# A change to a kernel

A Trainium2 kernel in raw Bass. Each change is traced through the code before it is run; then its result is given, and at the end why.

## The inputs

From the reference program:

~~~python
kernel_name = 'mk_adaln_d1_jaxref_r4_df1b01'
~~~

The reference program's inputs, by name, type and shape:

~~~text
L0_attn_x: float32 [4, 2048, 512]
L0_attn_Wqkv: float32 [1536, 512]
L0_attn_bqkv: float32 [1536]
L0_attn_Wo: float32 [512, 512]
L0_attn_bo: float32 [512]
L0_ffn_gate_weight: float32 [128, 512]
L0_ffn_gate_up_proj: float32 [48, 384, 512]
L0_ffn_down_proj: float32 [48, 512, 192]
L0_ffn_old_to_new: int32 [128]
L0_c: float32 [4, 512]
L0_wmod: float32 [512, 3072]
~~~

## The kernel

This version passes the check below. Parts that the changes do not touch are left out, as marked.

~~~python
from contextlib import ExitStack
import numpy as np
import concourse.bass as bass
from concourse import mybir
F32 = mybir.dt.float32
F32R = mybir.dt.float32r
BF16 = mybir.dt.bfloat16
I32 = mybir.dt.int32
ALU = mybir.AluOpType
ACT = mybir.ActivationFunctionType
AX = mybir.AxisListType
P = 128
NB, T, C, H, HD = 4, 2048, 512, 16, 32
KT = C // P
CH = 512
NCH = T // CH
TPC = CH // P
NT = T // P
GH = P // HD
NG = H // GH
NTOK = NB * T
NOLD, NEW, TOPK = 128, 48, 8
# ... lines 23 to 36 left out
KEPT = 753
K_U, K_ONE, K_MT = KEPT, KEPT + 128, KEPT + 256
NK = 1265
ONE = 1
# ... lines 41 to 67 left out
def plan():
    tiles = [(qb, c, min(CH, (qb + 1) * P - c * CH)) for qb in range(NT) for c in range(qb // TPC + 1)]
    units = [(j, kb) for j in range(NCH) for kb in range(0, TPC * (j + 1), 2)]
    return tiles, units
# ... lines 72 to 84 stand in the diff
    def parts(j, ct):
        return [("turn", j, ct), ("upper", j, ct), ("lower", j, ct)]
    spread = [[] for _ in range(NCK)]
    spread[3] = tiles(0)
    spread[6], spread[7] = tiles(1)[:4], tiles(1)[4:]
    spread[8] = [("most", 0, 0), ("row", 0, 0), ("negated", 0, 0)]
    for i, step in enumerate(tiles(2)):
# ... lines 92 to 109 left out
def stream():
    closing = [[] for _ in range(NU * H + 16)]
    beside = [[] for _ in range(NU * H)]
# ... lines 113 to 115 left out
    for hh in range(1, H):
        at = NU * (hh - 1) + TILES_FROM
        for i in range(NTILE):
            beside[at + i * NU // NTILE].append(("max", hh, i))
            if i in (FIRST_HALF - 1, NTILE - 1):
                half, n = int(i >= FIRST_HALF), at + i * NU // NTILE
                beside[n + 1].append(("most", hh, half))
                beside[n + 2].insert(0, ("row", hh, half))
# ... lines 124 to 150 stand in the diff
FIRST = [step for step in STEPS if step[0] in ("turn", "proj", "vproj")]
N_USE, N_ROW, N_DVE, N_FIRST, N_V = len(USES), 2 * H, len(EMPTIED), len(FIRST), NT
# ... lines 153 to 181 left out
        self.eng, self.sem, self.per = eng, sem, per
# ... lines 183 to 192 left out
def adaln_block(nc, x, wqkv, bqk, bv, wo, bo, cT, wmod, gwT, o2n_col, o2n_row, wgu, wdn, cos, sin, kst, out):
    with ExitStack() as ctx:
        sems = []
        def sem(name, bumped=True):
            s = ctx.enter_context(nc.semaphore(name))
            if bumped:
                sems.append(s)
            return s
        def dram(name, shape, dt=F32):
            return nc.dram_tensor(name, shape, dt, kind="Internal").ap()
# ... lines 203 to 208 stand in the diff
        at = [0]
        def place(name, shape, dt):
            size = int(np.prod(shape[1:])) * (2 if dt == BF16 else 4)
            t = nc.alloc_sbuf_tensor_at(name, shape, dt, offset=BASE + at[0])
            at[0] += (size + 63) // 64 * 64
            return t
        BASE = (nc.sbuf_base + 63) // 64 * 64
        K = place("consts", [P, KEPT], F32)
        modc = place("modc", [P, NB, 4 * KT], F32)
        modb = place("modb", [P, 4 * KT], F32)
# ... lines 219 to 224 stand in the diff
        negb = place("negb", [P, NOLD], F32)
        Racc = place("Racc", [P, 6, 256], F32)
        tot = place("tot", [P, NEW], F32)
        tcol = place("tcol", [P, TPC], F32)
# ... lines 229 to 245 stand in the diff
        st0 = place("st0", [P, 4, CH], F32R)
        vst0 = place("vst0", [P, TPC, NG * P], F32)
# ... lines 248 to 251 left out
        W_AT = at[0]
        W = place("W", [P, 2, KT, 3, NG * P], F32R)
        W_END, at[0] = at[0], W_AT + 4 * KT * 3 * NG * P
        Wraw = place("Wraw", [P, KT, 3, NG * P], F32)
        assert at[0] == W_END
        bqg = place("bqg", [P, NG, 2], F32)
# ... lines 258 to 278 stand in the diff
        csT = place("csT", [P, KT, NB], F32)
# ... lines 280 to 286 left out
        kset = place("kset", [P, NK - KEPT], F32)
        zrow = place("zrow", [HALF, ROW], F32)
        assert at[0] <= FRONT_AT
        at[0] = FRONT_AT
# ... lines 291 to 296 left out
        at[0] = PHASE
# ... lines 298 to 304 left out
        msk = place("msk", [P, TPC, NOLD], F32)
# ... lines 306 to 317 stand in the diff
        rsC = place("rsC", [P, TPC], F32)
        nmC = place("nmC", [P, TPC], F32)
# ... lines 320 to 329 stand in the diff
        tok1 = place("tok1", [P, 6, 16], F32)
        emp = place("emp", [P, 6, 16], F32)
        sidx = place("sidx", [P, 6, 16], I32)
# ... lines 333 to 341 left out
        PS = ctx.enter_context(nc.psum_tensor("PS", [P, 8, 512], F32))
        S1 = [PS[:, 0], PS[:, 1], PS[:, 2]]
        S2 = [PS[:, 3], PS[:, 4], PS[:, 5]]
        O = [PS[:, 6], PS[:, 7]]
# ... lines 346 to 364 left out
        turned = sem("turned")
# ... lines 366 to 368 left out
        h_upper = sem("h_upper")
# ... lines 370 to 375 stand in the diff
        rs_done = sem("rs_done")
        varC_ready = sem("varC_ready")
        rsC_done = sem("rsC_done")
        w_in = sem("w_in")
        bv_in = sem("bv_in")
        ones_set = sem("ones_set")
        q_shuf = sem("q_shuf")
        rope_mul = sem("rope_mul")
# ... lines 384 to 387 left out
        v_out = [sem("v_out0"), sem("v_out1")]
        v_in = [sem("v_in0"), sem("v_in1")]
# ... lines 390 to 395 left out
        s2_ready = sem("s2_ready")
# ... lines 397 to 405 stand in the diff
        c_in = [sem("c_in0"), sem("c_in1")]
        gabo = sem("gabo")
        wo_gated = sem("wo_gated")
        xg_ready = sem("xg_ready")
# ... lines 410 to 463 left out
        def wait_apart(eng, sem, value):
            eng.wait_ge(sem, value if sem in (scat, *xg_in) else ONE + value)
            eng.sem_inc(passed, 1)
        def meet(eng, n):
# ... lines 468 to 479 stand in the diff
            for s in sems:
                sp.sem_inc(s, HELD if s is landed else ONE)
            for dst, src in ((K[:, :], kst[:, 0:KEPT]), (kset[:, :], kst[:, KEPT:NK]), (csT[:, :, :], cT), (wm[:, :, :], wmod),
                             (oc[:, :], o2n_col), (orow[:, :], o2n_row.partition_broadcast(P))):
                sp.dma_start(dst, src).then_inc(consts_in, 16)
            for g in range(NG):
                sp.dma_start(Wraw[:, :, :, g * P:(g + 1) * P], wqkv[g].rearrange("p k (i c) -> p k i c", i=3)).then_inc(w_in, 16)
                sp.dma_start(bqg[:, g], bqk[g]).then_inc(w_in, 16)
# ... lines 488 to 490 left out
            for f in range(2):
                rows_of = slice(NTOK + f * HALF, NTOK + (f + 1) * HALF)
# ... lines 493 to 498 stand in the diff
                def load_tables(j):
                    for i, of in enumerate((cos, sin)):
                        sp.dma_start(cs[:, j % 2, i], of[:, j * CH:(j + 1) * CH]).then_inc(cs_in[j % 2], 16)
# ... lines 502 to 507 left out
                def stack(hh, j, parts):
                    cols = slice(j * CH, (j + 1) * CH)
                    for blk, pair in enumerate((parts[:, 0::2], parts[:, 1:3], parts[:, 0::3])):
                        sp.dma_start(QK[blk * HD:(blk + 1) * HD, hh % 2, :, cols].bitcast(F32), pair).then_inc(qk_in[hh % 2][j], 16)
                def store_parts(n):
                    j, g = divmod(n, NG)
                    wait_apart(sp, q_lo, NCK * b + n + 1)
# ... lines 515 to 536 stand in the diff
                                 mT[:, half].bitcast(F32)).then_inc(mrow_in[half], 16)
                def output_weights():
                    sp.dma_start(wot[:, :, :], wo).then_inc(rows_in, 16)
                    sp.dma_start(gwt[:, :, :], gwT).then_inc(rows_in, 16)
                    sp.dma_start(rows[:, 0], modd[b, GA * C:(GA + 1) * C].partition_broadcast(P)).then_inc(rows_in, 16)
# ... lines 542 to 554 stand in the diff
                        load_tables(j + 1)
                    if n == NG * 2 + 2:
# ... lines 557 to 559 left out
                    store_parts(n)
# ... lines 561 to 567 stand in the diff
                        wait_apart(sp, s2_ready, NPT_B * b + 2 * NU * (hh - 1))
# ... lines 569 to 587 stand in the diff
                        sp.dma_start(otc[:, j % 2, g], otd[b, g, :, j * CH:(j + 1) * CH]).then_inc(y_in[j % 2], 16)
# ... lines 589 to 598 left out
                def store_rows(j):
                    ci = NCH * b + j
                    wait_apart(sp, u_act, copied(N_TURNED) * b + copied(TURNED.index(("back", j, TPC - 1)) + 1))
# ... lines 602 to 607 stand in the diff
                        load_attention(j + 2)
                        load_tokens(j + 2)
# ... lines 610 to 615 stand in the diff
# ... lines 616 to 620 left out
            wait_apart(sp, gb_out, 16 * NB * H)
# ... lines 622 to 641 left out
        def _(pool):
# ... lines 643 to 646 left out
            for k in range(KT):
                last = nc.gpsimd.tensor_tensor(W[:, 1, k], Wraw[:, k], W[:, 0, k], ALU.subtract)
            last.then_inc(w_lower, 1)
# ... lines 650 to 659 stand in the diff
# ... lines 660 to 662 left out
                    elif kind == "lower":
                        _, j, ct = step
# ... lines 665 to 667 left out
                    elif kind == "second":
# ... lines 669 to 679 stand in the diff
                        chunk = NCK * b + n
                        table_of = cs[:, j % 2, i:i + 1].broadcast_to([P, 2, CH])
                        if n % NG == 0 and i == 0:
                            pool.wait_ge(cs_in[j % 2], ONE + 32 * (NCH // 2 * b + j // 2 + 1))
                        if i == 0:
                            pool.wait_ge(f_act, ONE + N_QT * b + taken_by(("proj", n, 1)))
                            if n >= 2:
                                pool.wait_ge(q_lo, ONE + chunk - 1)
                            nc.gpsimd.tensor_tensor(t1[:, n % 2], qraw[:, :, :], table_of, ALU.mult).then_inc(rope_mul, 1)
# ... lines 689 to 726 stand in the diff
# ... lines 727 to 730 left out
                        if j + 2 < NCH:
                            pool.wait_ge(c_in[j % 2], ONE + 32 * (b + 1))
                            nc.gpsimd.tensor_tensor(xc[:, j % 2], xc[:, j % 2], rows[:, 1:2].broadcast_to([P, TPC, C]), ALU.add).then_inc(xg_ready, 1)
# ... lines 734 to 755 left out
        def _(act):
# ... lines 757 to 762 left out
            with act.Fori(0, NB) as b:
                meet(act, 2 * b + 1)
                n0 = 0
                for step in STEPS:
                    kind = step[0]
                    if kind == "turn":
                        _, j, ct = step
# ... lines 770 to 775 left out
                    elif kind == "upper":
                        _, j, ct = step
                        act.wait_ge(f_act, ONE + N_QT * b + taken_by(("turn", j, ct)))
                        nc.scalar.activation(hTu[:, j % 2, ct], hraw[:, j % 2, ct], ACT.Copy).then_inc(h_upper, 1)
                    elif kind == "proj":
                        _, n, i = step
                        act.wait_ge(projected, ONE + 2 * NCK * b + 2 * n + i + 1)
                        act.wait_ge(rope_mul, ONE + 2 * (NCK * b + n))
                        nc.scalar.activation(qraw[:, i], FB[n0 % NFB], ACT.Identity, bias=bqg[:, n % NG, i:i + 1]).then_inc(f_act, 1)
# ... lines 785 to 787 left out
                    elif kind == "high":
                        n = step[1]
                        j, g = divmod(n, NG)
                        act.wait_ge(rope_add, ONE + NCK * b + n + 1)
                        act.wait_ge(st_out[n % 2], ONE + 16 * (NCK // 2 * b + n // 2))
                        if g == 2:
# ... lines 794 to 815 stand in the diff
                        for i in range(2):
                            t = 2 * (NU * hh + u) + i
# ... lines 818 to 824 stand in the diff
                for step in ROUTING:
                    kind, j = step[:2]
                    ci = NCH * b + j
                    if kind == "norm":
                        act.wait_ge(nm_ready, ONE + ci + 1)
                        act.wait_ge(u_ready, ONE + N_TURNED * b + (TURNED.index(("turn", j - 1, KT - 1)) + 1 if j else 0))
                        for t in range(TPC):
                            nc.scalar.activation(xn[:, t, :], x1[:, j % 2, t, :], ACT.Identity, bias=nmC[:, t:t + 1], scale=rsC[:, t:t + 1]).then_inc(xn_ready, 1)
                    elif kind == "turn":
# ... lines 834 to 837 left out
                        nc.scalar.activation(h2T[:, ct, :], PS[:, 2 + n % 2], ACT.Identity, bias=modb[:, 2 * KT + ct:2 * KT + ct + 1],
                                             scale=modb[:, 3 * KT + ct:3 * KT + ct + 1]).then_inc(u_act, 1)
# ... lines 840 to 877 left out
        def _(pe):
            mm = nc.tensor.matmul
# ... lines 880 to 889 left out
            with pe.Fori(0, NB) as b:
                meet(pe, 2 * b + 1)
                n0, n1 = 0, 0
                for step in STEPS:
# ... lines 894 to 912 left out
                    if kind == "turn":
                        _, j, ct = step
# ... lines 915 to 917 left out
                        last.then_inc(turned, 1)
                    elif kind == "proj":
                        _, n, i = step
# ... lines 921 to 926 stand in the diff
                            for w, h in TERMS:
                                last = mm(bank, W[:, w, k, i, g * P:(g + 1) * P], (hTu, hTl)[h][:, j % 2, k],
                                          start=(k, w, h) == (0, *TERMS[0]), stop=(k, w, h) == (KT - 1, *TERMS[-1]))
                        last.then_inc(projected, 1)
                    elif kind == "vproj":
                        _, j, t = step
# ... lines 933 to 937 left out
                    elif kind == "max":
                        _, hh, i = step
                        qb, c, w = TILES[i]
                        if qb % TPC == 0 and c == 0:
                            pe.wait_ge(qk_in[hh % 2][qb // TPC], ONE + 48 * (H // 2 * b + hh // 2 + 1))
                        mm(s1[:, 0:w], QK[0:3 * HD, hh % 2, 0, qb * P:(qb + 1) * P], QK[0:3 * HD, hh % 2, 1, c * CH:c * CH + w],
                           start=True, stop=True).then_inc(s1_ready, 1)
                    elif kind == "row":
                        _, hh, half = step
                        pe.wait_ge(max_all, ONE + 2 * (H * b + hh) + half + 1)
                        nc.tensor.transpose(s1[0:NT // 2, 0:P], mx[:, half * (NT // 2):(half + 1) * (NT // 2)], ident).then_inc(s1_ready, 1)
                    elif kind == "score":
                        _, hh, u = step
                        j, kb = UNITS[u]
# ... lines 952 to 960 stand in the diff
                            t, k = 2 * (NU * hh + u) + i, kb + i
                            first, masked = extent(j, k)
                            if t >= NS2:
                                pe.wait_ge(exp_done, ONE + NPT_B * b + t - NS2 + 1)
                            last = mm(S2[t % NS2][:, first:CH], QK[0:3 * HD + 1, hh % 2, 1, k * P:(k + 1) * P],
                                      QK[0:3 * HD + 1, hh % 2, 0, j * CH + first:(j + 1) * CH], start=True, stop=masked == 0)
                            if masked:
# ... lines 968 to 988 stand in the diff
# ... lines 989 to 998 left out
                    if kind == "out":
                        t = step[2]
                        if j == 0 and t == 0:
# ... lines 1002 to 1008 stand in the diff
                            last = mm(PS[:, t % 2], rows_of, wot[:, k, :], start=k == 0, stop=k == KT - 1)
# ... lines 1010 to 1100 left out
        def _(dve):
# ... lines 1102 to 1106 left out
            pre.link(v.tensor_scalar(ce[:, :, :], ce[:, :, :], 1.0, None, ALU.add))
            pre.link(v.reciprocal(ce[:, :, :], ce[:, :, :]))
            v.tensor_tensor(csT[:, :, :], csT[:, :, :], ce[:, :, :], ALU.mult).then_inc(cs_ready, 1)
# ... lines 1110 to 1115 stand in the diff
            pre.link(v.tensor_scalar(Mold[:, :], K[:, K_I48:K_I48 + NEW], ocf[:, :], None, ALU.is_equal))
# ... lines 1117 to 1119 left out
            for m in range(6):
# ... lines 1121 to 1124 left out
                elif m in (GA, GB):
# ... lines 1126 to 1129 left out
                    if m == GB:
                        v.tensor_tensor(dst, dst, sgn[:, :], ALU.mult).then_inc(mod_done, 1)
# ... lines 1132 to 1140 left out
            with dve.Fori(0, NB) as b:
# ... lines 1142 to 1145 left out
                for step in STEPS:
                    kind = step[0]
                    if kind == "stat":
                        j = step[1]
                        ci = NCH * b + j
                        own = xin[j % 2]
# ... lines 1152 to 1159 left out
                        v.tensor_scalar(rsA[:, :], mvA[:, :, 1], EPS, None, ALU.add).then_inc(var_ready, 1)
                        dve.wait_ge(rs_done, ONE + ci + 1)
                        for t in range(TPC):
                            v.tensor_scalar(own[:, t, :], own[:, t, :], mvA[:, t, 0:1], rsA[:, t:t + 1], ALU.subtract, ALU.mult).then_inc(xhat_ready, 1)
# ... lines 1164 to 1166 left out
                    elif kind == "vproj":
                        _, j, t = step
                        dve.wait_ge(valued, ONE + N_V * b + TPC * j + t + 1)
# ... lines 1170 to 1176 stand in the diff
                        n = step[1]
                        dve.wait_ge(rope_add, ONE + NCK * b + n)
                        wait_apart(dve, f_act, N_QT * b + taken_by(("proj", n, 1)))
                        v.stream_shuffle(qs[:, :, :], qraw[:, :, :], swap).then_inc(q_shuf, 1)
                    elif kind == "sum":
                        n = step[1]
                        dve.wait_ge(rope_mul, ONE + 2 * (NCK * b + n + 1))
                        v.tensor_tensor(t1[:, n % 2], t1[:, n % 2], qs[:, :, :], ALU.add).then_inc(rope_add, 1)
                    elif kind == "split":
                        n = step[1]
                        dve.wait_ge(q_hi, ONE + NCK * b + n + 1)
                        dve.wait_ge(rope_add, ONE + NCK * b + n + 1)
                        v.tensor_tensor(st[n % 2][:, 1::2], t1[:, n % 2], st[n % 2][:, 0::2], ALU.subtract).then_inc(q_lo, 1)
                    elif kind == "max":
# ... lines 1191 to 1197 stand in the diff
                            v.tensor_tensor_reduce(out=s1[:, 0:w], in0=s1[:, 0:w], in1=K[:, K_NEG + CH - w:K_NEG + CH],
                                                   scale=1.0, scalar=-3e38, op0=ALU.add, op1=ALU.max,
# ... lines 1200 to 1203 left out
                    elif kind == "most":
                        dve.wait_ge(s1_dve, ONE + N_DVE * b + EMPTIED[USES[n1 - 1]])
                        own = slice(step[2] * (NT // 2), (step[2] + 1) * (NT // 2))
                        v.reduce_max(mx[:, own], part[:, own, :], AX.X).then_inc(max_all, 1)
# ... lines 1208 to 1210 left out
                    elif kind == "negated":
                        _, hh, half = step
                        dve.wait_ge(mrow_in[half], ONE + 16 * (H * b + hh))
                        dve.wait_ge(s1_ready, ONE + N_USE * b + row_at + 1)
                        v.tensor_scalar(mT[:, half], S1[row_at % NS1][0:NT // 2, 0:P], -1.0, None, ALU.mult).then_inc(mt_ready, 1)
# ... lines 1216 to 1222 stand in the diff
                    ci = NCH * b + j
# ... lines 1224 to 1406 left out
~~~

## The check

Each version is built for the chip and then run in the instruction-level simulator with its race detector on. The run must end, and the outputs must be finite and agree with the reference within bounds. A version can fail by a data race, a semaphore race, a deadlock, NaN or inf, wrong values, a read of memory that it has not written, or a refusal by the build. The simulator fills memory that was never written with NaN and refuses most reads of bytes that still belong to an earlier tile.

## Change 1, to the kernel above

~~~diff
--- before.py
+++ after.py
@@ -72,13 +72,22 @@
 TILES, UNITS = plan()
 NTILE, NU = len(TILES), len(UNITS)
 ENDS = [max(u for u in range(NU) if UNITS[u][0] == j) for j in range(NCH)]
-NPT = 8
+SHAPES = ((2, 2), (3, 2, 3), (3, 3, 3, 3), (3, 3, 3, 3, 2, 2))
+ROUNDS = [(j, tuple(range(sum(shape[:r]), sum(shape[:r + 1])))) for j, shape in enumerate(SHAPES) for r in range(len(shape))]
+NR = len(ROUNDS)
+NPT, NSM, LAG = 12, 3, 3
 NS1 = NS2 = 3
 NCK = NCH * NG
 def extent(j, k):
     r = max(k - TPC * j, 0)
     first = 0 if (j, k) == (0, 1) else r * P
     return first, (r + 1) * P - first if k >= TPC * j else 0
+def tile_at(j, k):
+    return 2 * j * (j + 1) + k
+FIRST_ROUND = [min(r for r in range(NR) if ROUNDS[r][0] == j) for j in range(NCH)]
+LAST_ROUND = [max(r for r in range(NR) if ROUNDS[r][0] == j) for j in range(NCH)]
+DUE = [tile_at(j, ks[-1]) // 2 + LAG for j, ks in ROUNDS]
+ROUND_OF = {tile_at(j, k): r for r, (j, ks) in enumerate(ROUNDS) for k in ks}
 def front():
     def tiles(j):
         return [("max", 0, i) for i in range(NTILE) if TILES[i][0] // TPC == j]
@@ -124,27 +133,32 @@
                 closing[n + 2].append(("negated", hh, half))
     ends = {NU * hh + ENDS[j]: (hh, j) for hh in range(H) for j in range(NCH)}
     for n, (hh, j) in ends.items():
-        closing[n + 2].append(("copy", hh, j, 0))
-        closing[n + 3] += [("copy", hh, j, 1), ("add", hh, j)]
+        closing[n + LAG].append(("copy", hh, j))
         if hh % GH == GH - 1:
+            closing[n + 7].append(("join", hh // GH, j))
             for i in range(TPC):
-                closing[n + 6 + i].append(("inverse", hh // GH, j, i))
-            closing[n + 6 + TPC].append(("scale", hh // GH, j))
+                closing[n + 7 + i].append(("inverse", hh // GH, j, i))
+            closing[n + 7 + TPC].append(("scale", hh // GH, j))
+    due = [[] for _ in range(NU * H + 16)]
+    for hh in range(H):
+        for r in range(NR):
+            due[NU * hh + DUE[r]].append(("value", hh, r))
+            beside[min(NU * hh + DUE[r] - LAG, NU * H - 1)].append(("plus", hh, r))
     closing[NU * (H - 3)].append(("fold",))
     closing[NU * H + 2].append(("widen", 0))
     closing[NU * H + 6].append(("widen", 1))
     out = []
-    for n in range(NU * H):
-        out.append(("score", *divmod(n, NU)))
-        if n >= 2:
-            out.append(("value", *divmod(n - 2, NU)))
-        out += beside[n] + closing[n]
-    for n in range(NU * H, NU * H + 16):
-        if n < NU * H + 2:
-            out.append(("value", *divmod(n - 2, NU)))
+    for n in range(NU * H + 16):
+        if n < NU * H:
+            out.append(("score", *divmod(n, NU)))
+        out += due[n]
+        if n < NU * H:
+            out += beside[n]
         out += closing[n]
     return out
-NV, NPT_B = NU * H, 2 * NU * H
+NV, NPT_B = NR * H, 2 * NU * H
+def moved(nn):
+    return 16 * sum(3 if m % NCH == 0 else 4 for m in range(nn % 2, nn + 1, 2))
 STEPS = front() + stream()
 USES = [step for step in STEPS if step[0] in ("max", "row")]
 EMPTIED = {step: n + 1 for n, step in enumerate(step for step in STEPS if step[0] in ("max", "vproj"))}
@@ -203,6 +217,7 @@
         modd = dram("modd", [NB, 6 * C])
         otd = dram("otd", [NB, NG, P, T])
         qkd = dram("qkd", [NB, NG, P, 4, T])
+        wd = dram("wd", [P, 2, KT, 3, NG * P])
         vd = dram("vd", [NB, P, NT, NG * P])
         table = dram("table", [NROW, ROW])
         idxd = dram("idxd", [NEW * 256], I32)
@@ -219,6 +234,7 @@
         Ubf = place("Ubf", [P, P], BF16)
         onesbf = place("onesbf", [P, P], BF16)
         idbf = place("idbf", [P, P], BF16)
+        onesv = place("onesv", [P, HD], F32)
         mtbf = place("mtbf", [P, 2 * P], BF16)
         Mold = place("Mold", [P, NEW], F32)
         Mbf = place("Mbf", [P, NEW], BF16)
@@ -229,17 +245,15 @@
         PHASE = at[0]
         QK = place("QK", [P, 2, 2, T], F32R)
         QK_END = at[0]
-        V_AT = at[0]
-        V = place("V", [P, 2, NT, 6, HD], F32)
+        V = place("V", [P, 2, NT, P], F32)
         V_END = at[0]
         part = place("part", [P, NT, NCH], F32)
         mx = place("mx", [P, NT], F32)
         mT = place("mT", [NT // 2, 2, P], F32R)
-        PT_AT = at[0]
-        Pt = place("Pt", [P, NPT, CH], F32)
         OD_AT = at[0]
-        od = place("od", [P, 2, 2, CH], F32)
+        od = place("od", [P, 2, CH], F32)
         den = place("den", [P, T], F32)
+        OT_AT = at[0]
         ot = place("ot", [P, T], F32)
         FRONT_AT = at[0]
         hTu = place("hTu", [P, 2, KT, CH], F32R)
@@ -258,21 +272,26 @@
         stA = place("stA", [P, TPC, 6], F32)
         mvA = place("mvA", [P, TPC, 2], F32)
         rsA = place("rsA", [P, TPC], F32)
-        at[0] = X_AT = PT_AT + 2 * NPT * CH
         xin = [place("xin0", [P, TPC, C], F32), xin1]
-        assert at[0] <= OD_AT
+        SPARE_AT = at[0]
+        vst = [vst0, place("vst1", [P, TPC, NG * P], F32)]
+        at[0] = W_AT
+        Pt = place("Pt", [P, NPT, CH], F32)
+        Sm = place("Sm", [P, NSM, CH], F32)
+        o1 = place("o1", [P, T], F32)
+        o2 = place("o2", [P, T], F32)
+        assert at[0] <= W_END
         at[0] = OD_AT
         qraw = place("qraw", [P, 2, CH], F32)
         qs = place("qs", [P, 2, CH], F32)
         t1 = place("t1", [P, 2, 2, CH], F32)
-        vst = [vst0, place("vst1", [P, TPC, NG * P], F32)]
         assert at[0] <= FRONT_AT
         at[0] = QK_END - 8 * T
         hTl = place("hTl", [P, 2, KT, CH], F32R)
         at[0] = QK_END - 8 * T
         hraw = place("hraw", [P, 2, KT, CH], F32)
         assert at[0] <= QK_END
-        at[0] = V_END - 4 * NT * 6 * HD
+        at[0] = V_END - 4 * NT * P
         st = [st0, place("st1", [P, 4, CH], F32R)]
         assert at[0] <= V_END
         at[0] = PHASE
@@ -306,12 +325,13 @@
         gT = place("gT", [P, TPC, P], F32)
         mTb = place("mTb", [P, TPC, P], BF16)
         Aoh = place("Aoh", [P, TPC, NEW, 16], BF16)
-        B1 = place("B1", [P, TPC, 6, P], BF16)
         gN = place("gN", [P, TPC, NEW], F32)
         mN = place("mN", [P, TPC, NEW], BF16)
         pos = place("pos", [P, TPC, NEW], F32)
-        assert at[0] <= X_AT
-        at[0] = OD_AT
+        posi = place("posi", [P, TPC, NEW], I32)
+        assert at[0] <= OT_AT
+        at[0] = SPARE_AT
+        B1 = place("B1", [P, TPC, 6, P], BF16)
         B2 = place("B2", [P, TPC, 6, 2, P], BF16)
         stC = place("stC", [P, TPC, 6], F32)
         mvC = place("mvC", [P, TPC, 2], F32)
@@ -320,10 +340,8 @@
         lmx = place("lmx", [P, TPC], F32)
         top = place("top", [P, TPC, 8], F32)
         gs = place("gs", [P, TPC], F32)
-        posi = place("posi", [P, TPC, NEW], I32)
         hi = place("hi", [P, TPC, NEW], I32)
         lo = place("lo", [P, TPC, NEW], I32)
-        assert at[0] <= FRONT_AT - 4 * T
         at[0] = PHASE
         Rd = place("Rd", [P, 6, 2, 8, 16], F32)
         slot = place("slot", [P, 6, 2, 16], F32)
@@ -370,6 +388,7 @@
         h_lower = sem("h_lower")
         w_upper = sem("w_upper")
         w_lower = sem("w_lower")
+        w_out = sem("w_out")
         cs_in = [sem("cs_in0"), sem("cs_in1")]
         chA = sem("chA")
         var_ready = sem("var_ready")
@@ -397,9 +416,10 @@
         exp_done = sem("exp_done")
         pv_done = sem("pv_done")
         o_free = sem("o_free")
-        o_norm = sem("o_norm")
+        sum_done = sem("sum_done")
+        o_moved = [sem("o_moved0"), sem("o_moved1")]
         den_inv = sem("den_inv")
-        ot_ready = sem("ot_ready")
+        ot_ready = [sem("ot_ready%d" % j) for j in range(NCH)]
         ot_out = [sem("ot_out%d" % j) for j in range(NCH)]
         rows_in = sem("rows_in")
         y_in = [sem("y_in0"), sem("y_in1")]
@@ -468,12 +488,6 @@
             eng.sem_inc(passed, 1)
             eng.drain().then_inc(phase, 1)
             wait_apart(eng, phase, ENGINES * n)
-        def o_part(h, j, odd, what):
-            at = 2 * odd + (what + h) % 2
-            return O[j % 2][at * HD:(at + 1) * HD, :]
-        def values_and_ones(g, k, h):
-            at = h // 2 * 3 + h % 2
-            return V[:, g % 2, k, at:at + 2, :].rearrange("p a d -> p (a d)")
         block = ctx.enter_context(nc.Block())
         @block.sync
         def _(sp):
@@ -493,6 +507,9 @@
                 sp.dma_start(table[rows_of, :], zrow[:, :]).then_inc(mod_out, 16)
                 sp.dma_start(out[rows_of, :], zrow[:, 0:C]).then_inc(mod_out, 16)
             wait_apart(sp, mod_out, 80)
+            wait_apart(sp, w_lower, 1)
+            sp.dma_start(wd, W[:, :, :, :, :].bitcast(F32)).then_inc(w_out, 16)
+            wait_apart(sp, w_out, 16)
             with sp.Fori(0, NB) as b:
                 def load_input(j):
                     sp.dma_start(xin[j % 2][:, :, :], x[b, j].rearrange("(t p) c -> p t c", p=P)).then_inc(x_in[j % 2], 16)
@@ -515,22 +532,24 @@
                     if g == 0:
                         stack(0, j, st[n % 2][0:HD].bitcast(F32))
                     sp.dma_start(qkd[b, g, :, :, j * CH:(j + 1) * CH], st[n % 2][:, :, :].bitcast(F32)).then_inc(st_out[n % 2], 16)
-                def slots_of(g, tiles, heads):
-                    return ((V[:, g % 2, tiles, 0, :], heads[:, :, 0:HD]),
-                            (V[:, g % 2, tiles, 2:4, :].rearrange("p t a d -> p t (a d)"), heads[:, :, HD:3 * HD]),
-                            (V[:, g % 2, tiles, 5, :], heads[:, :, 3 * HD:P]))
                 def store_values(j):
+                    own = slice(TPC * j, TPC * (j + 1))
                     wait_apart(sp, s1_dve, N_DVE * b + EMPTIED["vproj", j, TPC - 1])
-                    sp.dma_start(vd[b, :, TPC * j:TPC * (j + 1), :], vst[j % 2][:, :, :]).then_inc(v_out[j % 2], 16)
-                    if j == 0:
-                        wait_apart(sp, ones_set, 5 * b + 3)
-                    for slot_of, heads in slots_of(0, slice(TPC * j, TPC * (j + 1)), vst[j % 2][:, :, 0:P]):
-                        sp.dma_start(slot_of, heads).then_inc(v_out[j % 2], 16)
+                    sp.dma_start(vd[b, :, own, :], vst[j % 2][:, :, :]).then_inc(v_out[j % 2], 16)
+                    sp.dma_start(V[:, 0, own, :], vst[j % 2][:, :, 0:P]).then_inc(v_out[j % 2], 16)
                 def load_values(g):
                     if g >= 2:
-                        wait_apart(sp, pv_done, NV * b + NU * GH * (g - 1))
-                    for slot_of, heads in slots_of(g, slice(0, NT), vd[b, :, :, g * P:(g + 1) * P]):
-                        sp.dma_start(slot_of, heads).then_inc(v_in[g % 2], 16)
+                        wait_apart(sp, pv_done, NV * b + NR * GH * (g - 1))
+                    sp.dma_start(V[:, g % 2], vd[b, :, :, g * P:(g + 1) * P]).then_inc(v_in[g % 2], 16)
+                def move(hh, j):
+                    nn = NCH * hh + j
+                    own, cols = slice(hh % GH * HD, (hh % GH + 1) * HD), slice(j * CH, (j + 1) * CH)
+                    if hh % GH == 0:
+                        wait_apart(sp, ot_out[j], 16 * ((NG - 1) * b + hh // GH))
+                    wait_apart(sp, o_free, NCH * H * b + nn + 1)
+                    for slot_of, whole in enumerate((ot, o1, o2, den)):
+                        if j or slot_of != 2:
+                            sp.dma_start(whole[own, cols], od[slot_of * HD:(slot_of + 1) * HD, nn % 2]).then_inc(o_moved[nn % 2], 16)
                 def max_row(hh, half):
                     wait_apart(sp, mt_ready, 2 * (H * b + hh) + half + 1)
                     sp.dma_start(QK[3 * HD:3 * HD + 1, hh % 2, 0, half * (T // 2):(half + 1) * (T // 2)].bitcast(F32),
@@ -542,13 +561,12 @@
                     sp.dma_start(rows[:, 1], bo.partition_broadcast(P)).then_inc(rows_in, 16)
                 def store_group(g, chunks):
                     for j in chunks:
-                        wait_apart(sp, ot_ready, NCK * b + NCH * g + j + 1)
+                        wait_apart(sp, ot_ready[j], NG * b + g + 1)
                         cols = slice(j * CH, (j + 1) * CH)
                         sp.dma_start(otd[b, g, :, cols], ot[:, cols]).then_inc(ot_out[j], 16)
                 for n in range(NCK):
                     j, g = divmod(n, NG)
-                    if g == 0 and j + 2 < NCH:
-                        wait_apart(sp, turned, KT * (NCH * b + j + 1))
+                    if g == 1 and j + 2 < NCH:
                         load_input(j + 2)
                     if g == 1 and 0 < j < NCH - 1:
                         wait_apart(sp, rope_mul, 2 * (NCK * b + NG * j))
@@ -561,7 +579,7 @@
                 store_values(NCH - 1)
                 for i in range(2):
                     wait_apart(sp, st_out[i], 16 * (NCK // 2) * (b + 1))
-                    wait_apart(sp, v_out[i], 64 * (NCH // 2) * (b + 1))
+                    wait_apart(sp, v_out[i], 32 * (NCH // 2) * (b + 1))
                 for hh in range(1, H + 1):
                     g, h = divmod(hh, GH)
                     if hh >= 2:
@@ -569,19 +587,27 @@
                     if hh < H:
                         for j in range(NCH):
                             stack(hh, j, qkd[b, g, h * HD:(h + 1) * HD, :, j * CH:(j + 1) * CH])
+                    if hh >= 2:
+                        move(hh - 2, NCH - 1)
                     max_row(hh - 1, 1)
+                    move(hh - 1, 0)
                     if h == 0 and g == NG - 1:
                         output_weights()
                     at = b * T + (hh - 1) * P
                     sp.dma_start(table[bass.ds(at, P), GATE:ROW], modd[b, GB * C:(GB + 1) * C].partition_broadcast(P)).then_inc(gb_out, 16)
                     if h == 1 and hh > 1:
-                        store_group(g - 1, range(1, NCH))
+                        store_group(g - 1, range(1, NCH - 1))
+                    move(hh - 1, 1)
                     if hh < H:
                         max_row(hh, 0)
+                    if h == 1 and hh > 1:
+                        store_group(g - 1, range(NCH - 1, NCH))
+                    move(hh - 1, 2)
                     if h == 1 and g + 1 < NG:
                         load_values(g + 1)
                     if h == 0 and g < NG:
                         store_group(g - 1, range(1))
+                move(H - 1, NCH - 1)
                 def load_attention(j):
                     wait_apart(sp, ot_out[j], 16 * (NG - 1) * (b + 1))
                     for g in range(NG - 1):
@@ -602,6 +628,7 @@
                     sp.dma_start(table[bass.ds(ci * CH, CH), 0:C].rearrange("(t p) c -> p t c", p=P), h2[:, :, :]).then_inc(h2_out, 16)
                     wait_apart(sp, n_sb, ci + 1)
                     sp.dma_start(table[bass.ds(ci * CH, CH), C:GATE].rearrange("(t p) c -> p t c", p=P), gN[:, :, :]).then_inc(g_out, 16)
+                sp.dma_start(W[:, :, :, :, :].bitcast(F32), wd).then_inc(w_in, 16)
                 store_tokens(0)
                 for j in range(NCH):
                     if j + 2 < NCH:
@@ -610,6 +637,7 @@
                     if j + 1 < NCH:
                         store_tokens(j + 1)
                     store_rows(j)
+                wait_apart(sp, w_in, 16 * (b + 1) + 128)
                 for i in range(2):
                     wait_apart(sp, x1_out[i], 32 * (b + 1))
                 wait_apart(sp, h2_out, 64 * (b + 1))
@@ -650,10 +678,8 @@
             with pool.Fori(0, NB) as b:
                 meet(pool, 2 * b + 1)
                 nc.gpsimd.memset(QK[3 * HD:3 * HD + 1, 0, 1, :].bitcast(F32), 1.0).then_inc(ones_set, 1)
-                wait_apart(pool, ones_set, 5 * b + 1)
+                wait_apart(pool, ones_set, 3 * b + 1)
                 nc.gpsimd.memset(part[:, :, :], -3e38).then_inc(ones_set, 1)
-                nc.gpsimd.memset(V[:, 0, :, 1::3, :], 1.0).then_inc(ones_set, 1)
-                adds, wide = 0, (ones_set, ONE + 5 * b + 3)
                 for step in STEPS:
                     kind = step[0]
                     if kind == "stat":
@@ -669,11 +695,9 @@
                         for i in range(2):
                             wait_apart(pool, st_out[i], 16 * (NCK // 2) * (b + 1))
                         wait_apart(pool, valued, N_V * (b + 1))
-                        wait_apart(pool, wide[0], wide[1] - ONE)
+                        wait_apart(pool, rope_mul, 2 * NCK * (b + 1))
                         nc.gpsimd.memset(QK[3 * HD:3 * HD + 1, 1, 1, :].bitcast(F32), 1.0).then_inc(ones_set, 1)
-                        wait_apart(pool, ones_set, 5 * b + 4)
-                        nc.gpsimd.memset(V[:, 1, :, 1::3, :], 1.0).then_inc(ones_set, 1)
-                        wide = (ones_set, ONE + 5 * (b + 1))
+                        wait_apart(pool, ones_set, 3 * b + 3)
                     elif kind == "mul":
                         _, n, i = step
                         j = n // NG
@@ -689,38 +713,42 @@
                         else:
                             pool.wait_ge(q_shuf, ONE + chunk + 1)
                             nc.gpsimd.tensor_tensor(qs[:, :, :], qs[:, :, :], table_of, ALU.mult).then_inc(rope_mul, 1)
-                        wide = (rope_mul, ONE + 2 * chunk + i + 1)
                     elif kind == "fold":
-                        pool.wait_ge(o_norm, ONE + NCH * H * b + adds)
                         pool.wait_ge(rows_in, ONE + 64 * (b + 1))
                         nc.gpsimd.tensor_tensor(rows[:, 1], rows[:, 0], rows[:, 1], ALU.mult).then_inc(gabo, 1)
                         for k in range(KT):
                             nc.gpsimd.tensor_tensor(wot[:, k], wot[:, k], rows[:, 0], ALU.mult).then_inc(wo_gated, 1)
-                        wide = (wo_gated, ONE + KT * (b + 1))
                     elif kind == "widen":
                         j = step[1]
-                        pool.wait_ge(o_norm, ONE + NCH * H * b + adds)
                         pool.wait_ge(gabo, ONE + b + 1)
                         pool.wait_ge(c_in[j % 2], ONE + 32 * b + 16)
                         nc.gpsimd.tensor_tensor(xc[:, j % 2], xc[:, j % 2], rows[:, 1:2].broadcast_to([P, TPC, C]), ALU.add).then_inc(xg_ready, 1)
-                        wide = (xg_ready, ONE + NCH * b + j + 1)
-                    elif kind == "add":
-                        _, hh, j = step
-                        nn = NCH * hh + j
-                        own, cols = slice(hh % GH * HD, (hh % GH + 1) * HD), slice(j * CH, (j + 1) * CH)
-                        pool.wait_ge(*wide)
-                        pool.wait_ge(o_norm, ONE + NCH * H * b + adds)
-                        pool.wait_ge(o_free, ONE + NCH * H * b + nn + 1)
-                        nc.gpsimd.tensor_tensor(ot[own, cols], ot[own, cols], od[own, nn % 2, 0], ALU.add)
-                        nc.gpsimd.tensor_tensor(den[own, cols], den[own, cols], od[own, nn % 2, 1], ALU.add).then_inc(o_norm, 1)
-                        adds += 1
+                    elif kind == "plus":
+                        _, hh, r = step
+                        j, ks = ROUNDS[r]
+                        at = NR * hh + r
+                        pool.wait_ge(exp_done, ONE + NPT_B * b + 2 * NU * hh + tile_at(j, ks[-1]) + 1)
+                        if at >= NSM:
+                            pool.wait_ge(pv_done, ONE + NV * b + at - NSM + 1)
+                        of = [Pt[:, (2 * NU * hh + tile_at(j, k)) % NPT] for k in ks]
+                        for i in range(1, len(ks)):
+                            first, _ = extent(j, ks[i])
+                            total = Sm[:, at % NSM, first:CH]
+                            last = nc.gpsimd.tensor_tensor(total, of[0][:, first:CH] if i == 1 else total, of[i][:, first:CH], ALU.add)
+                        last.then_inc(sum_done, 1)
+                    elif kind == "join":
+                        _, g, j = step
+                        nn = NCH * (GH * g + GH - 1) + j
+                        cols = slice(j * CH, (j + 1) * CH)
+                        pool.wait_ge(o_moved[nn % 2], ONE + moved(NCH * H - 2 + nn % 2) * b + moved(nn))
+                        nc.gpsimd.tensor_tensor(ot[:, cols], ot[:, cols], o1[:, cols], ALU.add)
+                        if j:
+                            nc.gpsimd.tensor_tensor(ot[:, cols], ot[:, cols], o2[:, cols], ALU.add)
                     elif kind == "scale":
                         _, g, j = step
                         cols = slice(j * CH, (j + 1) * CH)
-                        pool.wait_ge(o_norm, ONE + NCH * H * b + adds)
                         pool.wait_ge(den_inv, ONE + TPC * (NCK * b + NCH * g + j + 1))
-                        nc.gpsimd.tensor_tensor(ot[:, cols], ot[:, cols], den[:, cols], ALU.mult).then_inc(ot_ready, 1)
-                        wide = (ot_ready, ONE + NCK * b + NCH * g + j + 1)
+                        nc.gpsimd.tensor_tensor(ot[:, cols], ot[:, cols], den[:, cols], ALU.mult).then_inc(ot_ready[j], 1)
                 meet(pool, 2 * b + 2)
                 for step in ROUTING:
                     if step[0] == "stat":
@@ -794,22 +822,14 @@
                             act.wait_ge(qk_in[0][j], ONE + 48 * (H // 2 * b + 1))
                         nc.scalar.activation(st[n % 2][:, 0::2], t1[:, n % 2], ACT.Copy).then_inc(q_hi, 1)
                     elif kind == "copy":
-                        _, hh, j, odd = step
+                        _, hh, j = step
                         nn = NCH * hh + j
-                        own, cols = slice(hh % GH * HD, (hh % GH + 1) * HD), slice(j * CH, (j + 1) * CH)
-                        act.wait_ge(pv_done, ONE + NV * b + NU * hh + ENDS[j] + 1)
-                        act.wait_ge(o_norm, ONE + NCH * H * b + max(nn - 1, 0))
+                        act.wait_ge(pv_done, ONE + NV * b + NR * hh + LAST_ROUND[j] + 1)
+                        if nn >= 2:
+                            act.wait_ge(o_moved[nn % 2], ONE + moved(NCH * H - 2 + nn % 2) * b + moved(nn - 2))
                         if nn == 0:
                             act.wait_ge(q_lo, ONE + NCK * (b + 1))
-                            act.wait_ge(v_out[1], ONE + 64 * (NCH // 2) * (b + 1))
-                        if hh % GH == 0:
-                            act.wait_ge(ot_out[j], ONE + 16 * ((NG - 1) * b + hh // GH))
-                        if odd:
-                            nc.scalar.activation(od[own, nn % 2, 0], o_part(hh % GH, j, 1, 0), ACT.Copy)
-                            nc.scalar.activation(od[own, nn % 2, 1], o_part(hh % GH, j, 1, 1), ACT.Copy).then_inc(o_free, 1)
-                        else:
-                            nc.scalar.activation(ot[own, cols], o_part(hh % GH, j, 0, 0), ACT.Copy)
-                            nc.scalar.activation(den[own, cols], o_part(hh % GH, j, 0, 1), ACT.Copy)
+                        nc.scalar.activation(od[:, nn % 2], O[j % 2], ACT.Copy).then_inc(o_free, 1)
                     elif kind == "score":
                         _, hh, u = step
                         j, kb = UNITS[u]
@@ -818,7 +838,7 @@
                             first, _ = extent(j, kb + i)
                             act.wait_ge(s2_ready, ONE + NPT_B * b + t + 1)
                             if t >= NPT:
-                                act.wait_ge(pv_done, ONE + NV * b + (t - NPT) // 2 + 1)
+                                act.wait_ge(pv_done, ONE + NV * b + NR * ((t - NPT) // (2 * NU)) + ROUND_OF[(t - NPT) % (2 * NU)] + 1)
                             nc.scalar.activation(Pt[:, t % NPT, first:CH], S2[t % NS2][:, first:CH], ACT.Exp, scale=SCALE).then_inc(exp_done, 1)
                 meet(act, 2 * b + 2)
                 n = 0
@@ -921,6 +941,7 @@
                         j, g = divmod(n, NG)
                         if n == 0 and i == 0:
                             pe.wait_ge(w_lower, ONE + 1)
+                            pe.wait_ge(w_in, ONE + 16 * b + 128)
                         if g == 0 and i == 0:
                             pe.wait_ge(h_lower, ONE + KT * (NCH * b + j + 1))
                         for k in range(KT):
@@ -952,9 +973,9 @@
                         if kb == 0 and j % 2 == 0:
                             pe.wait_ge(mrow_in[j // 2], ONE + 16 * (H * b + hh + 1))
                             if hh == 1:
-                                wait_apart(pe, ones_set, 5 * b + 5)
+                                wait_apart(pe, ones_set, 3 * b + 3)
                             if hh == 0:
-                                wait_apart(pe, ones_set, 5 * b + 3)
+                                wait_apart(pe, ones_set, 3 * b + 2)
                                 pe.wait_ge(f_act, ONE + N_QT * (b + 1))
                                 pe.wait_ge(s1_dve, ONE + N_DVE * b + EMPTIED["vproj", NCH - 1, TPC - 1])
                         for i in range(2):
@@ -968,21 +989,26 @@
                                 last = mm(S2[t % NS2][:, first:first + masked], idbf[:, :], mtbf[:, 2 * P - masked:2 * P], start=False, stop=True)
                             last.then_inc(s2_ready, 1)
                     elif kind == "value":
-                        _, hh, u = step
-                        j, kb = UNITS[u]
-                        g, n, nn = hh // GH, NU * hh + u, NCH * hh + j
-                        pe.wait_ge(exp_done, ONE + NPT_B * b + 2 * n + 2)
-                        if hh == 0 and kb % TPC == 0 and kb >= TPC * j:
-                            pe.wait_ge(v_out[j % 2], ONE + 64 * (NCH // 2 * b + j // 2 + 1))
-                        if hh % GH == 0 and g > 0 and u == 0:
-                            pe.wait_ge(v_in[g % 2], ONE + 48 * ((2 * b + g // 2 + 1) if g % 2 else b + 1))
-                        if kb == 0 and nn >= 2:
+                        _, hh, r = step
+                        j, ks = ROUNDS[r]
+                        g, h, at, nn = hh // GH, hh % GH, NR * hh + r, NCH * hh + j
+                        pe.wait_ge(sum_done, ONE + NV * b + at + 1)
+                        if hh == 0:
+                            c = ks[-1] // TPC
+                            pe.wait_ge(v_out[c % 2], ONE + 32 * (NCH // 2 * b + c // 2 + 1))
+                        if h == 0 and g > 0 and r == 0:
+                            pe.wait_ge(v_in[g % 2], ONE + 16 * ((2 * b + g // 2 + 1) if g % 2 else b + 1))
+                        if r == FIRST_ROUND[j] and nn >= 2:
                             pe.wait_ge(o_free, ONE + NCH * H * b + nn - 1)
-                        for i in range(2):
-                            first, _ = extent(j, kb + i)
-                            last = mm(O[j % 2][2 * i * HD:2 * (i + 1) * HD, first:CH], values_and_ones(g, kb + i, hh % GH),
-                                      Pt[:, (2 * n + i) % NPT, first:CH], start=kb == 0, stop=kb == TPC * j + 2)
-                        last.then_inc(pv_done, 1)
+                        begins, ends = r == FIRST_ROUND[j], r == LAST_ROUND[j]
+                        of = [Pt[:, (2 * NU * hh + tile_at(j, k)) % NPT] for k in ks]
+                        firsts = [extent(j, k)[0] for k in ks]
+                        for i, k in enumerate(ks):
+                            mm(O[j % 2][i * HD:(i + 1) * HD, firsts[i]:CH], V[:, g % 2, k, h * HD:(h + 1) * HD], of[i][:, firsts[i]:CH],
+                               start=begins, stop=ends)
+                        if firsts[1] > firsts[0]:
+                            mm(O[j % 2][3 * HD:P, firsts[0]:firsts[1]], onesv[:, :], of[0][:, firsts[0]:firsts[1]], start=begins, stop=ends)
+                        mm(O[j % 2][3 * HD:P, firsts[1]:CH], onesv[:, :], Sm[:, at % NSM, firsts[1]:CH], start=begins, stop=ends).then_inc(pv_done, 1)
                 meet(pe, 2 * b + 2)
                 n = 0
                 for step in ROUTING:
@@ -1002,7 +1028,7 @@
                             pe.wait_ge(wo_gated, ONE + KT * (b + 1))
                         if t == 0:
                             pe.wait_ge(y_in[j % 2], ONE + 48 * (2 * b + j // 2 + 1))
-                            pe.wait_ge(ot_ready, ONE + NCK * b + NCH * (NG - 1) + j + 1)
+                            pe.wait_ge(ot_ready[j], ONE + NG * (b + 1))
                         pe.wait_ge(y_used, ONE + TPC * NCH * b + max(TPC * j + t - 1, 0))
                         for k in range(KT):
                             rows_of = otc[:, j % 2, k, t * P:(t + 1) * P] if k < NG - 1 else ot[:, j * CH + t * P:j * CH + (t + 1) * P]
@@ -1110,6 +1136,7 @@
             v.tensor_copy(Ubf[:, :], kset[:, K_U - KEPT:K_U - KEPT + P])
             v.tensor_copy(onesbf[:, :], kset[:, K_ONE - KEPT:K_ONE - KEPT + P])
             v.tensor_copy(idbf[:, :], K[:, K_ID:K_ID + P])
+            v.tensor_copy(onesv[:, :], kset[:, K_ONE - KEPT:K_ONE - KEPT + HD])
             v.tensor_copy(mtbf[:, :], kset[:, K_MT - KEPT:K_MT - KEPT + 2 * P])
             v.tensor_copy(tcol[:, :], K[:, K_T4:K_T4 + TPC])
             pre.link(v.tensor_copy(ocf[:, :], oc[:, :]))
@@ -1170,7 +1197,7 @@
                         if j == 0 and t == 0:
                             dve.wait_ge(bv_in, ONE + 16 * (b + 1))
                         if t == 0:
-                            dve.wait_ge(v_out[j % 2], ONE + 64 * (NCH // 2 * b + j // 2))
+                            dve.wait_ge(v_out[j % 2], ONE + 32 * (NCH // 2 * b + j // 2))
                         v.tensor_tensor(vst[j % 2][:, t], FB[n0 % NFB], bvg[:, :], ALU.add).then_inc(s1_dve, 1)
                         n0 += 1
                     elif kind == "shuffle":
@@ -1191,7 +1218,7 @@
                         _, hh, i = step
                         qb, cc, w = TILES[i]
                         if hh == 0 and i == 0:
-                            wait_apart(dve, ones_set, 5 * b + 3)
+                            wait_apart(dve, ones_set, 3 * b + 2)
                         s1 = S1[n1 % NS1]
                         wait_apart(dve, s1_ready, N_USE * b + n1 + 1)
                         if cc == qb // TPC:
@@ -1216,7 +1243,8 @@
                     elif kind == "inverse":
                         _, g, j, i = step
                         cols = slice(j * CH + i * P, j * CH + (i + 1) * P)
-                        dve.wait_ge(o_norm, ONE + NCH * H * b + NCH * (GH * g + GH - 1) + j + 1)
+                        nn = NCH * (GH * g + GH - 1) + j
+                        dve.wait_ge(o_moved[nn % 2], ONE + moved(NCH * H - 2 + nn % 2) * b + moved(nn))
                         v.reciprocal(den[:, cols], den[:, cols]).then_inc(den_inv, 1)
                 meet(dve, 2 * b + 2)
                 def gates(j):
~~~

### Trace

1. The diff in order.
- Constants: SHAPES, ROUNDS, NR, NPT 8→12, NSM=3, LAG=3, `tile_at`, DUE, ROUND_OF.
- `stream()`: one `copy`; `join`, `plus` and `value` per round; NV = NR*H; `moved`.
- DRAM `wd`; SBUF `onesv`; V loses its ones columns; od is halved; Pt, Sm, o1, o2 lie over W; xin0, vst1, B1, B2, posi move.
- Semaphores: w_out, sum_done, o_moved[2] and ot_ready[4] are new; o_norm goes.
- SP: save and reload W, one-piece values, `move`, load_input at g==1, group stores split.
- Pool: ones_set 5→3, `wide` gone, `plus`, `join`. ACT: 128-partition copy. PE: three value quadrants plus a ones quadrant. DVE: `onesv`, new waits.

2. Round arithmetic. Shapes sum to 4, 8, 12, 16, so NR = 15. NU = 2+4+6+8 = 20, and `tile_at` starts at 0, 4, 12, 24, matching two tiles per unit. DUE is the last tile's unit plus 3. The latest value lands at 319+3 = 322, the latest scale at 319+11 = 330, and the lists hold 336. Nothing is dropped.

3. Pt ring. Can exp of tile t wait on a value that needs it? It waits for the round of t-12, whose last tile is at most t-10. That value follows the score of unit (t-10)//2+3, at most tile t-3. Score t-3 needs exp t-6. No cycle. Sm: `plus` waits `pv_done` of round at-3; in the tightest run (units 18, 19, 20, 21) that value is due at the new round's own unit, three units before the new value. This closes too.

4. Sums and columns. Every first round has firsts all 0, `extent(0,1)` included, so `start=begins` covers 0:512 in each quadrant used. Round (2,3) of j=0 has firsts 256, 384: ones times Pt covers 256:384 and ones times Sm covers 384:512. Round (5,6,7) has 128, 256, 384: Sm holds P5+P6 on 256:384 and all three on 384:512. Denominators are complete. Output widths are 32 partitions starting at 0, 32, 64, 96, one quadrant each, so no `start` clears another group's bits, as the Trainium skill's PSUM page states for bank × quadrant.

5. Quadrant 64:96. For j=3 the last rounds have two tiles, so that quadrant's last matmul has stop=False. Is the read wrong? `pv_done` of LAST_ROUND orders it, and the same PSUM page says that on hardware `last_mm` has no effect and a synchronised partial read is allowed. For j=0 the quadrant is not written at all, yet `activation(od[:, nn % 2], O[j % 2], ACT.Copy)` reads it. `move` skips it through `if j or slot_of != 2`, and `join` skips o2. On later heads the bytes are from j=2. On head 0 of the first batch they must come from the front, if FB contains bank 6; FB's definition is left out. As data those bytes would go no further than od, but the check also fails a read of memory that was never written.

6. Value fences. v_out gets two DMAs, 32 per chunk and 64 per parity per batch; SP, DVE and PE all use 32·(2b+…). A round spanning chunks waits only for its last chunk, but chunk 0 was waited for at j=0, and so on. v_in takes 16 per load: parity 1 twice, parity 0 once, agreeing with the expression. st1 is 8192 bytes at V slot 1, and SP waits `st_out` for both before `load_values(1)`.

7. ones_set: QK slot 0, part, QK slot 1 give 3 per batch; the waits 3b+1, 3b+2, 3b+3 agree. Can `rope_mul` 2*NCK*(b+1) lie ahead of a mul on Pool? The same step already waits all `st_out`, which needs every `q_lo` and hence every mul. No.

8. `copy` and `move`. o_moved counts 3 DMAs for j=0 and 4 otherwise; `moved(nn)` sums the same. Can later increments satisfy a wait early? Move nn+2 needs copy nn+2, which waits for `moved(nn-2)` in its own numbering, that is, nn's full count. So no two moves of one parity overlap. Totals per batch use nn 62 and 63, the last of each parity. The final joins wait for 60 to 63, so od and o1/o2 are settled before the meet.

9. Aliases of od, den, ot. qraw 4096, qs 4096, t1 8192 occupy the first 16384 of 20480 bytes, over od, den and the head of ot. Copy 0 waits `q_lo` for all 16 chunks, after all mul, sum and split reads. The den and ot DMAs follow `o_free`. A new group waits `ot_out[j]`, whose store waits `ot_ready[j]`, after join and scale have read o1, o2, den.

10. SP order as a deadlock question. In iteration hh: move(hh-2,3), copy due at offset 2 of head hh-1; max_row half 1, needed at unit 6; move 0, offset 4; stores j=1,2, scales by offset 2; move 1, offset 8; max_row(hh,0); store j=3, scale at offset 10; move 2, offset 14; store j=0, scale at offset 12. Offsets nearly ascend and each wait lies on earlier work. DVE's inverse for j=2 at offset 18 needs max_row(hh,0), whose half-0 tiles end 5 units after TILES_FROM; half 1 ends at 19 past it and must reach unit 6 of the next head, so TILES_FROM is small. No cycle.

11. W region. Pt 24576 + Sm 6144 + o1 8192 + o2 8192 = 47104 ≤ 49152. First exp needs `s2_ready` after the front's matmuls; the Trainium skill's TensorE page says matmuls finish in program order, so W is no longer read. `wd` is written after `w_lower` and waited for by `w_out`. The reload follows the second meet; SP waits 16(b+1)+128, and PE waits 16b+128: initial 8 DMAs give 128. Agrees. Does a routing buffer or wot lie over W? Their placement lines 291 to 304 are left out. The buffers placed after xin0 lie past W_END.

12. load_input. The `turned` wait is gone. At n = 4j+1, `store_parts(4j)` has waited `q_lo`, which follows proj 4j, which waits `h_lower` for all of chunk j, after its turns. The overwrite is ordered. Whether stat(j+2) precedes split(4j) on DVE sits in omitted lines of `front()`.

13. Pool read-after-write. `plus` adds into Sm twice and `join` into ot twice with no wait. All have 128 partitions, so each Q7 core rereads only its own; the GPSIMD page's warning concerns partitions written by a different core. Narrow ops remaining in the batch loop are QK memsets, each followed by a ones_set wait. scale follows join in the same manner and waits den_inv.

14. `onesv` is 32 columns of the kset ones, written beside `mtbf` and `idbf` before the batch loop's meet; float32 with float32 Pt is a legal matmul pair. Space: FRONT_AT falls 28672 bytes; xin0 8192, B1 6144, B2 12288 and the small tiles of about 2.1 KiB return about the same. The absolute total cannot be formed, since several sizes are left out; posi was moved out of that run.

15. Weighing. No certain fault was found. The riskiest access is the whole-bank copy with quadrant 64:96 unwritten for j=0, closed for data by `if j or slot_of != 2` but open for head 0 if FB excludes bank 6. Next are unseen placements beside W and the tight space. The forecast is a pass, with reserve for those.

Verdict before the run: it passes the check (chance of passing: 66 in 100).

### Result

The version failed with a data race.

~~~text
RaceCondition: Single-core race (core 0)
READ(Sm_86) without proper synchronization with prior op WRITE(Sm_86) which is Pool instruction #70, but this READ is only synchronized with Pool instructions through #67.
Prior Instruction I-3052 :  PL TensorTensor wait:S[exp_done]>=R[Pool_tmp_3049] out=[dt.float32@Sm_86_set+1024:[[1536, 128], [1, 512]]] in=[dt.float32@Pt_85_set+2048:[[6144, 128], [1, 512]], dt.float32@Pt_85_set+2560:[[6144, 128], [1, 512]]] op=AluOpType.add 
Current Instruction I-3053 :  PL TensorTensor out=[dt.float32@Sm_86_set+1024:[[1536, 128], [1, 512]]] in=[dt.float32@Sm_86_set+1024:[[1536, 128], [1, 512]], dt.float32@Pt_85_set+3072:[[6144, 128], [1, 512]]] op=AluOpType.add  update:S[sum_done]++1
~~~

## Why change 1 failed

Another version passed the same check. Against the failing version (the hunks that bear on the fault; one other is left out):

~~~diff
--- before.py
+++ after.py
@@ -76,6 +76,7 @@
 ROUNDS = [(j, tuple(range(sum(shape[:r]), sum(shape[:r + 1])))) for j, shape in enumerate(SHAPES) for r in range(len(shape))]
 NR = len(ROUNDS)
 NPT, NSM, LAG = 12, 3, 3
+N_JOIN = 2 * NCH - 1
 NS1 = NS2 = 3
 NCK = NCH * NG
 def extent(j, k):
@@ -87,6 +88,9 @@
 FIRST_ROUND = [min(r for r in range(NR) if ROUNDS[r][0] == j) for j in range(NCH)]
 LAST_ROUND = [max(r for r in range(NR) if ROUNDS[r][0] == j) for j in range(NCH)]
 DUE = [tile_at(j, ks[-1]) // 2 + LAG for j, ks in ROUNDS]
+LAST_USE = {(j, i): r for r, (j, ks) in enumerate(ROUNDS) for i in range(len(ks))}
+N_SUM = sum(len(ks) - 1 for _, ks in ROUNDS)
+SUMS = [sum(len(ks) - 1 for _, ks in ROUNDS[:r + 1]) for r in range(NR)]
 ROUND_OF = {tile_at(j, k): r for r, (j, ks) in enumerate(ROUNDS) for k in ks}
 def front():
     def tiles(j):
@@ -417,6 +421,7 @@
         pv_done = sem("pv_done")
         o_free = sem("o_free")
         sum_done = sem("sum_done")
+        joined = sem("joined")
         o_moved = [sem("o_moved0"), sem("o_moved1")]
         den_inv = sem("den_inv")
         ot_ready = [sem("ot_ready%d" % j) for j in range(NCH)]
@@ -734,19 +739,22 @@
                         for i in range(1, len(ks)):
                             first, _ = extent(j, ks[i])
                             total = Sm[:, at % NSM, first:CH]
-                            last = nc.gpsimd.tensor_tensor(total, of[0][:, first:CH] if i == 1 else total, of[i][:, first:CH], ALU.add)
-                        last.then_inc(sum_done, 1)
+                            if i == 2:
+                                pool.wait_ge(sum_done, ONE + N_SUM * H * b + N_SUM * hh + SUMS[r] - 1)
+                            nc.gpsimd.tensor_tensor(total, of[0][:, first:CH] if i == 1 else total, of[i][:, first:CH], ALU.add).then_inc(sum_done, 1)
                     elif kind == "join":
                         _, g, j = step
                         nn = NCH * (GH * g + GH - 1) + j
                         cols = slice(j * CH, (j + 1) * CH)
                         pool.wait_ge(o_moved[nn % 2], ONE + moved(NCH * H - 2 + nn % 2) * b + moved(nn))
-                        nc.gpsimd.tensor_tensor(ot[:, cols], ot[:, cols], o1[:, cols], ALU.add)
+                        nc.gpsimd.tensor_tensor(ot[:, cols], ot[:, cols], o1[:, cols], ALU.add).then_inc(joined, 1)
                         if j:
-                            nc.gpsimd.tensor_tensor(ot[:, cols], ot[:, cols], o2[:, cols], ALU.add)
+                            pool.wait_ge(joined, ONE + N_JOIN * (NG * b + g) + 2 * j)
+                            nc.gpsimd.tensor_tensor(ot[:, cols], ot[:, cols], o2[:, cols], ALU.add).then_inc(joined, 1)
                     elif kind == "scale":
                         _, g, j = step
                         cols = slice(j * CH, (j + 1) * CH)
+                        pool.wait_ge(joined, ONE + N_JOIN * (NG * b + g) + 2 * j + 1)
                         pool.wait_ge(den_inv, ONE + TPC * (NCK * b + NCH * g + j + 1))
                         nc.gpsimd.tensor_tensor(ot[:, cols], ot[:, cols], den[:, cols], ALU.mult).then_inc(ot_ready[j], 1)
                 meet(pool, 2 * b + 2)
@@ -992,7 +1000,7 @@
                         _, hh, r = step
                         j, ks = ROUNDS[r]
                         g, h, at, nn = hh // GH, hh % GH, NR * hh + r, NCH * hh + j
-                        pe.wait_ge(sum_done, ONE + NV * b + at + 1)
+                        pe.wait_ge(sum_done, ONE + N_SUM * H * b + N_SUM * hh + SUMS[r])
                         if hh == 0:
                             c = ks[-1] // TPC
                             pe.wait_ge(v_out[c % 2], ONE + 32 * (NCH // 2 * b + c // 2 + 1))
~~~

The message names the pair: both are Pool adds of one `plus` step. `Sm_86_set+1024` is slot 2, and the inputs at 2048, 2560 and 3072 are Pt slots 4, 5 and 6. This is round 2 of head 0, `(1, (0, 1, 2))`, the first three-tile round.

At `i == 1` the add writes `total`. At `i == 2` the next add reads `total`, while only `last.then_inc(sum_done, 1)` signals. Nothing between them waits on the first write, so the read is ordered only through #67, not #70. The rule comes from the message: Pool program order does not count as ordering for a read of an earlier Pool write.

The repair gives every add its own `sum_done` increment and puts `pool.wait_ge(sum_done, ... + SUMS[r] - 1)` before the `i == 2` add. PE's target becomes `SUMS[r]`. This is a real completion wait, so it cures the order.

Harm on a chip is not settled. Both adds start at partition 0 and cover 128, so each core rereads its own partitions. The GPSIMD page's measured stale read concerns a different core. It says a core starts the next instruction after finishing its share, but not that its pushed writes have landed by then.

The trace in hindsight. Step 13 went wrong. It found the pair ("`plus` adds into Sm twice and `join` into ot twice with no wait") and closed it with "each Q7 core rereads only its own". That turned a warning about different cores into a permission for the same core.

The printed code argued otherwise. The removed Pool lines `pool.wait_ge(o_norm, ONE + NCH * H * b + adds)` made Pool wait on its own `o_norm` before each `add` and `scale`, and the diff put no such wait in their place.

"scale follows join in the same manner and waits den_inv" is also false as a fence: `den_inv` comes from DVE, which waits on `o_moved`, not on `join`. The `join` and `scale` pairs thus had the same fault (not run); the passing version orders them with `joined`.

The passing version also defines `LAST_USE`, the last round of each j that has an i-th tile, but the lines that use it are not printed; whether step 5's missing `stop` for j=3 would have failed is not run.

Step 14's byte sum leaves out the 128 bytes of `onesv`: FRONT_AT falls 28544 bytes, not 28672.

To carry over. When a change puts chained Pool operations on one buffer, or removes Pool's waits on its own semaphore, check each read of an earlier Pool write for a wait on that write's completion. Equal partition ranges do not satisfy this race detector.
